# A change to a kernel

A Trainium2 kernel in raw Bass. Each change is traced through the code before it is run; then its result is given, and at the end why.

## The inputs

The reference program's inputs, by name, type and shape:

~~~text
L0_attn_x: float32 [2, 1024, 128]
L0_attn_w_down_q: float32 [64, 128]
L0_attn_w_down_kv: float32 [64, 128]
L0_attn_w_up_q: float32 [1024, 64]
L0_attn_w_up_k: float32 [1024, 64]
L0_attn_w_up_v: float32 [1024, 64]
L0_attn_w_out: float32 [128, 1024]
L0_attn_ln_scale: float32 [128]
L0_attn_ln_bias: float32 [128]
L0_ffn_gate_w: float32 [128, 8]
L0_ffn_gate_b: float32 [8]
L0_ffn_w1: float32 [8, 128, 512]
L0_ffn_b1: float32 [8, 512]
L0_ffn_w2: float32 [8, 512, 128]
L0_ffn_b2: float32 [8, 128]
L0_c: float32 [2, 128]
L0_wmod: float32 [128, 768]
~~~

## The kernel

This version passes the check below. Parts that the changes do not touch are left out, as marked.

~~~python
from contextlib import ExitStack
import numpy as np
import concourse.bass as bass
from concourse import mybir
ALU = mybir.AluOpType
ACT = mybir.ActivationFunctionType
AX = mybir.AxisListType
F32 = mybir.dt.float32
F32R = mybir.dt.float32r
I32 = mybir.dt.int32
P = 128
B, S, D = 2, 1024, 128
H, DH, LAT = 16, 64, 64
NT = B * S // P
TB = S // P
HP = H // 2
NPAIR = B * HP
HALF = 512
QUART = 256
NSTEP = 2 * TB
NGRP = NSTEP // 2
NMAX = 2 * TB
E, F = 8, 512
NSL = TB + E - 1
GS = 3
# ... lines 26 to 36 left out
def build(nc, t, out):
    ctx = ExitStack()
    with ctx:
# ... lines 40 to 45 left out
        x_sb = sb("x_sb", [P, NT, D])
        h0 = sb("h0", [P, NT, D])
        hn = sb("hn", [P, NT, D])
        hT = sb("hT", [P, B * S])
        cq = sb("cq", [P, B * S], F32R)
        ck = sb("ck", [P, B * S], F32R)
# ... lines 52 to 54 left out
        wmod_sb = sb("wmod_sb", [P, 6 * D])
        wd_sb = sb("wd_sb", [P, 2, 2 * LAT])
        c_col = sb("c_col", [P, B])
        c_e = sb("c_e", [P, 3, B])
        c_rep = sb("c_rep", [P, B, P])
        mod = sb("mod", [P, B, 6, D])
        lns = sb("lns", [P, 2])
        bst = sb("bst", [P, NT, 6])
        mv = sb("mv", [P, NT, 2])
        sd = sb("sd", [P, 2, NT])
        shift = sb("shift", [P, TB])
        rot = sb("rot", [P, 2, S])
# ... lines 67 to 70 left out
        tmp = sb("tmp", [P, HALF])
        q_hi = sb("q_hi", [P, 3, S], F32R)
        q_lo = sb("q_lo", [P, 3, S], F32R)
        k_hi = sb("k_hi", [P, 3, S], F32R)
        k_lo = sb("k_lo", [P, 3, S], F32R)
        hi_of, lo_of = (q_hi, k_hi), (q_lo, k_lo)
        one_row = sb("one_row", [P, P], F32R)
        neg_row = sb("neg_row", [P, 2, S], F32R)
        probs = sb("probs", [P, 4, 2, HALF])
        acc = sb("acc", [P, 2, 2, HALF])
        mx = sb("mx", [P, 2, 2, TB])
        nm = sb("nm", [P, 2, 2, 4], F32R)
        den = sb("den", [P, HALF])
        denc = sb("denc", [P, 2, 2, 4])
        rc = sb("rc", [P, 2, 2, 4])
        rr = sb("rr", [P, 2, HALF])
        ou = sb("ou", [P, 2, HALF])
        h2T = sb("h2T", [P, S])
        w_first = sb("w_first", [P, WROW])
        moe = sb("moe", [P, 4 * GS + 2, D])
        hid_sb = sb("hid_sb", [P, 2, HALF])
        rt_sb = sb("rt_sb", [P, 12, TB * E])
        rd_dram = nc.dram_tensor("rd_dram", [2, 2, HALF], F32, kind="Internal").ap()
        xs_dram = [nc.dram_tensor(f"xs_dram{b}", [NSL * P, D], F32, kind="Internal").ap() for b in range(B)]
        ys_dram = [nc.dram_tensor(f"ys_dram{b}", [NSL * P, D], F32, kind="Internal").ap() for b in range(B)]
        flat = lambda a: a.rearrange("p a n -> p (a n)")
        p_flat = probs[:].rearrange("p s h n -> p (s h n)")
        wuv_sb = w_first[0:64, 0:H * LAT].rearrange("p (h l) -> p h l", h=H)
        wo_sb = p_flat[0:64, 0:H * D].rearrange("p (h d) -> p h d", h=H)
        g_tmp, g_abs = [probs[:, 2 + n, 0, :].rearrange("p (b m d) -> p b m d", b=B, m=2) for n in range(2)]
# ... lines 101 to 106 stand in the diff
              + [hT[:, 0:WROW]])
        w1_sb = [x[:, 0:F] for x in wb]
        w2_sb = [x[:, F:2 * F] for x in wb]
        b1_sb = [x[:, 2 * F:2 * F + F // P] for x in wb]
        b2_sb = [x[:, WROW - D:WROW] for x in wb]
        xs = moe[:, 0:2 * GS, :].rearrange("p (g t) d -> p g t d", g=2)
        ys = moe[:, 2 * GS:4 * GS, :].rearrange("p (g t) d -> p g t d", g=2)
        xT = [moe[:, 4 * GS + n, :] for n in range(2)]
        hid = [hid_sb[:, n, :] for n in range(2)]
        rt = [rt_sb[:], wmod_sb[:].rearrange("p (a n) -> p a n", a=12)]
        gw_sb = sb("gw_sb", [P, E])
        gb_sb = sb("gb_sb", [P, E])
        zero = sb("zero", [P, D])
        tri = sb("tri", [P, P])
        ones_sq = sb("ones_sq", [P, P])
        half_neg = sb("half_neg", [P, TB])
# ... lines 123 to 130 left out
        slot = sb("slot", [P, NT], I32)
        eid = sb("eid", [P, B * NSL], I32)
        ps_s = pb("ps_s", (P, 4, HALF))
        ps_m = pb("ps_m", (P, 2, HALF))
        ps_o = pb("ps_o")
        ps_x = pb("ps_x")
        signals = {
            "cond_exp": "exp(-c) is there (scalar)",
            "cond_wide": "silu(c) as equal columns (vector)",
            "mod_product": "a part of the modulations is in PSUM (tensor)",
            "mod_copied": "and in SBUF (scalar)",
            "mod_scales": "1 is added to the scales (vector)",
            "gates": "the gates are kept away from zero (vector)",
            "residual": "a batch's x has its gated first block input (gpsimd)",
            "g_product": "half of the folded output weights is in PSUM (tensor)",
# ... lines 146 to 153 stand in the diff
            "tile_norm_1": "the same for batch 1 (scalar)",
            "features_T": "four tiles transposed (tensor)",
# ... lines 156 to 162 stand in the diff
            "tables": "gpsimd's constants",
            "pool_step": "gpsimd's steps that read each other",
            "vector_step": "vector's steps that read each other",
            "weights_split": "a step of the split of a pair's up projections (gpsimd)",
            "up_product": "a part of q or k and its swapped twin are in PSUM (tensor)",
            "turned": "a product with cos or sin (vector)",
            "rotated": "their sum: a part of the rotated q or k, in PSUM (vector)",
            "upper": "its upper bits (scalar)",
            "lower": "its lower bits; its banks are free (vector)",
            "up_copied": "pair 1: a part and its twin are in SBUF (scalar)",
            "pool_turned": "pair 1: a product with cos or sin (gpsimd)",
            "pool_rotated": "pair 1: their sum (gpsimd)",
            "pool_upper": "pair 1: its upper bits (scalar)",
            "pool_lower": "pair 1: its lower bits (gpsimd)",
            "max_product": "both heads' scores of 128 queries for the maxima (tensor)",
            "max_reduced": "their rows' maxima (vector)",
            "max_row": "both heads' maxima of half the queries, negated (vector)",
            "scores": "both heads' scores of a step, less the maximum (tensor)",
            "probs": "their probabilities (scalar)",
            "sums": "values times a step's probabilities, both heads (tensor)",
            "added": "a step is in the sums of probabilities (gpsimd)",
            "added_last": "the same for head 1 of the last pair's second half (vector)",
# ... lines 185 to 187 left out
            "sums_copied": "latent sums of half a pair are in SBUF (scalar)",
            "divided": "and divided (vector)",
            "out_product": "half a pair's share of the output (tensor)",
            "out_added": "and added to x (vector)",
            "var2_ready": "variances after the attention (vector)",
            "inv2_ready": "their inverse roots (gpsimd)",
            "norm2": "a batch's second block input (vector)",
            "norm2_T": "half of it transposed (tensor)",
            "norm2_features": "and in SBUF (scalar)",
            "logit_product": "a batch's logits (tensor)",
            "logits": "biased, less their maximum (vector)",
            "logit_exp": "their exponentials (scalar)",
# ... lines 200 to 213 left out
        c_in, wmod_in, lns_in, down_in, rot_in, vo_in, gatew_in = [
            sem(n) for n in ("c_in", "wmod_in", "lns_in", "down_in", "rot_in", "vo_in", "gatew_in")]
        x_in = [sem(f"x_in{b}") for b in range(B)]
# ... lines 217 to 229 left out
        def n_add(p, st):
            half, kt = divmod(st, TB)
            return 2 * (TB - 1) * p + (TB - 1) * half + max(kt, 1)
        def n_add_last(st):
            return max(st - TB, 1)
        def wait_adds(eng, p, st):
            eng.wait_ge(s["added"], n_add(p, st))
# ... lines 237 to 246 left out
        def lowers(q):
            return (s["pool_lower"], 4) if q == 1 else (s["lower"], all_units(q))
        def all_units(q):
            return n_unit(q, 3 if q < 2 else 7)
        def unit_columns(q, u):
            if q < 2:
                w, half = WIDE_UNITS[u]
                return w, slice(half * HALF, (half + 1) * HALF)
            w, quarter = UNITS[u]
            return w, slice(quarter * QUART, (quarter + 1) * QUART)
# ... lines 257 to 265 left out
        def rows(h):
            return slice(64 * h, 64 * h + 64)
        T_H2, T_CN = 6, 9
        T_BANK = [ps_s[:, 0, :], ps_s[:, 1, :], ps_m[:, 0, :], ps_m[:, 1, :]]
        C_BANK = [ps_s[:, 2, :], ps_s[:, 3, :], ps_s[:, 0, :], ps_s[:, 1, :],
                  ps_m[:, 0, :], ps_m[:, 1, :], ps_o[:], ps_x[:]]
        V_BANK = [ps_m[:, 0, :], ps_m[:, 0, :]]
        U_BANKS = [(ps_s[:, 0, :], ps_s[:, 1, :]), (ps_s[:, 2, :], ps_s[:, 3, :]), (ps_m[:, 0, :], ps_m[:, 1, :]), (ps_o[:], ps_x[:])]
        def unit_banks(q, u):
            return U_BANKS[u] if q < 2 else (ps_x[:, 0:QUART], ps_x[:, QUART:HALF])
        def max_banks(q, n):
            return ps_s[:, 2 * (n % 2):2 * (n % 2) + 2, :] if q == 0 else ps_m[:]
        @block.tensor
        def _(pe):
            pe.wait_ge(s["cond_wide"], 1)
            pe.wait_ge(wmod_in, 16)
            for b in range(B):
# ... lines 283 to 296 stand in the diff
                    ins = nc.tensor.transpose(T_BANK[g][:, n * P:(n + 1) * P], hn[:, 4 * g + n, :], ident[:])
                ins.then_inc(s["features_T"], 1)
            def latent(n):
                b, half, w = n // 4, n % 4 // 2, n % 2
                pe.wait_ge(s["features"], 2 * b + half + 1)
                nc.tensor.matmul(C_BANK[n], wd_sb[:, w, :], hT[:, b * S + half * HALF:b * S + (half + 1) * HALF],
                                 start=True, stop=True).then_inc(s["latent_product"], 1)
            def values(b):
                for n in range(TB):
                    k = TB * b + n
                    ins = nc.tensor.matmul(V_BANK[b][:, n * LAT:(n + 1) * LAT], hT[:, k * P:(k + 1) * P],
                                           wd_sb[:, 1, 0:LAT], start=True, stop=True)
                ins.then_inc(s["value_product"], 1)
            def up(q, u):
# ... lines 311 to 325 stand in the diff
                    for n, m in enumerate((wh, wl)):
                        ins = nc.tensor.matmul(bank, m[:, q % 2, w, twin, :], src, start=(n == 0), stop=(n == 1))
                ins.then_inc(s["up_product"], 1)
            def maxima(q, n):
# ... lines 330 to 334 left out
                bank = max_banks(q, n)
                for h in range(2):
                    ins = nc.tensor.matmul(bank[:, h, :], q_hi[rows(h), q % 3, qt * P:(qt + 1) * P],
                                           k_hi[rows(h), q % 3, kh * HALF:(kh + 1) * HALF], start=True, stop=True)
                ins.then_inc(s["max_product"], 1)
            def score(p, st):
                half, kt = divmod(st, TB)
# ... lines 342 to 349 left out
                kc, qc = slice(kt * P, (kt + 1) * P), slice(half * HALF, (half + 1) * HALF)
                bank = [ps_s[:, 2 * (st % 2) + h, :] for h in range(2)]
                for h in range(2):
                    nc.tensor.matmul(bank[h], k_hi[rows(h), p % 3, kc], q_hi[rows(h), p % 3, qc], start=True, stop=False)
                for h in range(2):
                    nc.tensor.matmul(bank[h], k_lo[rows(h), p % 3, kc], q_hi[rows(h), p % 3, qc], start=False, stop=False)
                for h in range(2):
                    nc.tensor.matmul(bank[h], k_hi[rows(h), p % 3, kc], q_lo[rows(h), p % 3, qc], start=False, stop=False)
                for h in range(2):
                    ins = nc.tensor.matmul(bank[h], one_row[rows(h), :], neg_row[rows(h), p % 2, qc], start=False, stop=True)
                ins.then_inc(s["scores"], 1)
            def pv(p, st):
                half, kt = divmod(st, TB)
# ... lines 363 to 365 left out
                for h in range(2):
                    ins = nc.tensor.matmul(ps_o[64 * h:64 * h + 64, :], c_all[:, (p // HP) * TB + kt, :], probs[:, st % 4, h, :],
                                           start=(kt == 0), stop=(kt == TB - 1))
                ins.then_inc(s["sums"], 1)
            def denominators(p, half, bank):
                wait_adds(pe, p, TB * half + TB - 1)
                for h in range(2):
                    ins = nc.tensor.matmul(bank[64 * h:64 * h + 64, :], ones[:], acc[:, half, h, :], start=True, stop=True)
                ins.then_inc(s["den_product"], 1)
            def outputs(p, half, bank):
                pe.wait_ge(s["divided"], n_part(p, half))
                if p % HP == 0 and half == 0:
                    pe.wait_ge(s["g_gated"], p // HP + 1)
                for n in range(4):
                    ins = nc.tensor.matmul(bank[:, n * P:(n + 1) * P], ou[:, half, n * P:(n + 1) * P],
                                           g_all[:, p // HP, p % HP, :], start=True, stop=True)
                ins.then_inc(s["out_product"], 1)
            pe.wait_ge(s["tables"], 1)
            pe.wait_ge(down_in, 16)
            for g in range(2):
                pe.wait_ge(s["mod_copied"], g + 1)
                transposed(g)
# ... lines 388 to 397 stand in the diff
                maxima(0, n)
                if n == 1:
                    up(1, 2)
                    up(1, 3)
# ... lines 402 to 408 left out
                    latent(5)
                if n == 8:
                    pe.wait_ge(s["up_copied"], 4)
# ... lines 412 to 418 stand in the diff
                pe.wait_ge(s["norm2"], b + 1)
                for g in range(2):
                    for n in range(4):
                        ins = nc.tensor.transpose(ps_m[:, g, n * P:(n + 1) * P], h2[:, TB * b + 4 * g + n, :], ident[:])
                    ins.then_inc(s["norm2_T"], 1)
            def logits(b):
                pe.wait_ge(s["norm2_features"], 2 * b + 2)
                for n in range(TB):
                    ins = nc.tensor.matmul(ps_m[:, 0, n * E:(n + 1) * E], h2T[:, n * P:(n + 1) * P], gw_sb[:],
                                           start=True, stop=True)
                ins.then_inc(s["logit_product"], 1)
            def counts_before(b):
                pe.wait_ge(s["counts"], b + 1)
                last_tile = rt[b][:, 9, :].rearrange("p (e t) -> p e t", e=E)[:, :, TB - 1]
                nc.tensor.matmul(ps_m[:, 1, 0:E], tri[:], last_tile, start=True, stop=True)
                nc.tensor.matmul(ps_m[:, 1, E:2 * E], ones_sq[:], last_tile, start=True, stop=True).then_inc(s["counts_before"], 1)
            for p in range(NPAIR):
                for g in range(NGRP):
# ... lines 437 to 450 left out
                    if p + 2 <= LAST:
                        up(p + 2, g)
# ... lines 453 to 473 left out
            def slots_T(i, k):
# ... lines 475 to 478 left out
                nc.tensor.transpose(ps_s[:, 2, 0:P], xs[:, g % 2, i % GS, :], ident[:]).then_inc(s["slots_T"], 1)
            def up_e(i, k):
# ... lines 481 to 483 left out
                for c in range(4):
                    ins = nc.tensor.matmul(ps_s[:, i % 2, c * P:(c + 1) * P], w1_sb[i][:, c * P:(c + 1) * P], xT[i % 2],
                                           start=True, stop=True)
                ins.then_inc(s["hidden_product"], 1)
            def down_e(i, k):
                pe.wait_ge(s["hidden"], k + 1)
                ge(pe, s["y_copied"], k)
                for c in range(4):
                    ins = nc.tensor.matmul(ps_s[:, 3, 0:D], hid[i % 2][:, c * P:(c + 1) * P],
# ... lines 493 to 505 left out
            pe.wait_ge(s["probs"], NSTEP * NPAIR)
# ... lines 507 to 517 left out
            down_e(2 * GS - 1, NG * GS - 1)
        @block.scalar
        def _(act):
            act.wait_ge(c_in, 16)
# ... lines 522 to 528 stand in the diff
                dst = mod[:, n // 2, 3 * (n % 2):3 * (n % 2) + 3, :].rearrange("p a d -> p (a d)")
                nc.scalar.copy(dst, ps_s[:, n, 0:3 * D]).then_inc(s["mod_copied"], 1)
            def normalised(dst, src, n):
                act.wait_ge(s["inv_ready"], n + 1)
                for k in range(TB, NT):
                    ins = nc.scalar.activation(dst[:, k, :], src[:, k, :], ACT.Identity, bias=shift[:, k - TB:k - TB + 1],
                                               scale=sd[:, 0, k:k + 1])
# ... lines 536 to 546 stand in the diff
                act.wait_ge(s["features_T"], g + 1)
                nc.scalar.activation(hT[:, g * HALF:(g + 1) * HALF], T_BANK[g], ACT.Identity,
                                     bias=lns[:, 1:2], scale=lns[:, 0:1]).then_inc(s["features"], 1)
            def latent_upper(n):
                half, w = divmod(n % 4, 2)
# ... lines 552 to 557 stand in the diff
            def upper(q, u):
                w, c = unit_columns(q, u)
                act.wait_ge(s["rotated"], n_unit(q, u))
                if q >= 3:
                    act.wait_ge(s["scores"], n_step(q - 3, NSTEP - 1))
                nc.scalar.copy(hi_of[w][:, q % 3, c], unit_banks(q, u)[0]).then_inc(s["upper"], 1)
            def expo(p, st):
                act.wait_ge(s["scores"], n_step(p, st))
                n = n_step(p, st) - 4
                if n > 0:
                    act.wait_ge(s["sums"], n)
                    wait_adds(act, *divmod(n - 1, NSTEP))
                nc.scalar.activation(probs[:, st % 4, :, :], ps_s[:, 2 * (st % 2):2 * (st % 2) + 2, :], ACT.Exp,
                                     scale=SCALE).then_inc(s["probs"], 1)
            def o_out(p, half):
                act.wait_ge(s["sums"], NSTEP * p + TB * half + TB)
                ge(act, s["out_product"], n_part(p, half) - 2)
                nc.scalar.copy(ou[:, half, :], ps_o[:]).then_inc(s["sums_copied"], 1)
            def den_out(p, half, bank):
                act.wait_ge(s["den_product"], n_part(p, half))
                ge(act, den_cols_in, 32 * (2 * p + half))
                nc.scalar.copy(den[:], bank).then_inc(s["den_read"], 1)
            features(0)
# ... lines 581 to 588 stand in the diff
                    act.wait_ge(s["pool_lower"], u - 1)
                straight, swapped = unit_banks(1, u)
                nc.scalar.copy(turn_a[u % 2], straight)
                nc.scalar.copy(turn_b[u % 2], swapped).then_inc(s["up_copied"], 1)
            def upper_1(u):
# ... lines 594 to 618 stand in the diff
                    nc.scalar.copy(h2T[:, g * HALF:(g + 1) * HALF], ps_m[:, g, :]).then_inc(s["norm2_features"], 1)
            def exp_logits(b):
                act.wait_ge(s["logits"], b + 1)
                nc.scalar.activation(rt[b][:, 1, :], rt[b][:, 0, :], ACT.Exp).then_inc(s["logit_exp"], 1)
            for p in range(NPAIR):
                for g in range(NGRP):
                    if g == 0 and p > 0:
                        den_out(p - 1, 0, ps_s[:, 2, :])
                    if g == 4 and p > 0:
                        den_out(p - 1, 1, ps_s[:, 2, :])
# ... lines 629 to 645 left out
            def hidden(i, k):
                act.wait_ge(s["hidden_product"], k + 1)
                ge(act, s["y_product"], k - 1)
                for c in range(4):
                    ins = nc.scalar.activation(hid[i % 2][:, c * P:(c + 1) * P], ps_s[:, i % 2, c * P:(c + 1) * P], ACT.Relu,
                                               bias=b1_sb[i][:, c:c + 1])
                ins.then_inc(s["hidden"], 1)
            def slots_out(i, k):
                act.wait_ge(s["slots_T"], k + 1)
                ge(act, s["hidden_product"], k - 1)
                nc.scalar.copy(xT[i % 2], ps_s[:, 2, 0:P]).then_inc(s["slots_in"], 1)
            def y_out(i, k):
                act.wait_ge(s["y_product"], k + 1)
                ge(act, group_out[i // GS], 16 * (k // (2 * GS)))
                nc.scalar.copy(ys[:, i // GS, i % GS, :], ps_s[:, 3, 0:D]).then_inc(s["y_copied"], 1)
# ... lines 661 to 675 left out
        def _(pool):
            V = nc.gpsimd
            V.memset(ident[:], 0.0).then_inc(s["pool_step"], 1)
            pool.wait_ge(s["pool_step"], 1)
# ... lines 680 to 682 left out
            V.memset(half_neg[:], -0.5)
            V.memset(again[:], 1.0).then_inc(s["pool_step"], 1)
            V.memset(zero[:], 0.0).then_inc(s["pool_step"], 1)
            pool.wait_ge(s["pool_step"], 3)
# ... lines 687 to 693 left out
            def split(q):
                pool.wait_ge(up_in, 16 * (q + 1))
                if q >= 2:
                    pool.wait_ge(s["up_product"], n_up(q - 2, 3 if q < 4 else 7))
                tiles = lambda a: a.rearrange("p w a c -> p (w a) c")
                hi, lo, whole = tiles(wh[:, q % 2, :, :, :]), tiles(wl[:, q % 2, :, :, :]), tiles(wu[:])
                one = ones_sq[:].unsqueeze(1).to_broadcast([P, 4, P])
# ... lines 701 to 706 stand in the diff
            def gated(b):
                pool.wait_ge(s["g_copied"], 2)
                pool.wait_ge(s["value_product"], b + 1)
                V.tensor_tensor(g_all[:, b, :, :], g_raw.rearrange("p (j d) -> p j d", d=D),
                                mod[:, b, 2:3, :].to_broadcast([P, HP, D]), ALU.mult).then_inc(s["g_gated"], 1)
            def residual(b, step):
                tb = slice(b * TB, (b + 1) * TB)
                if step == 0:
                    pool.wait_ge(s["tile_norm_1" if b else "tile_norm"], TB)
                    V.tensor_tensor(h0[:, tb, :], h0[:, tb, :], wide(b, 2), ALU.mult).then_inc(s["residual"], 1)
# ... lines 717 to 730 stand in the diff
                    pool.wait_ge(s["norm1"], 1)
                    pool.wait_ge(s["mod_scales"], 1)
# ... lines 733 to 747 stand in the diff
                if u == 0:
                    pool.wait_ge(rot_in, 32)
                pool.wait_ge(s["up_copied"], u + 1)
                V.tensor_tensor(a, a, cos_sb[:, c], ALU.mult).then_inc(s["pool_turned"], 1)
                V.tensor_tensor(b, b, sin_sb[:, c], ALU.mult).then_inc(s["pool_turned"], 1)
                pool.wait_ge(s["pool_turned"], 2 * u + 2)
                V.tensor_tensor(a, a, b, ALU.add).then_inc(s["pool_rotated"], 1)
            def lower_1(u):
                w, c = unit_columns(1, u)
                pool.wait_ge(s["pool_upper"], u + 1)
                V.tensor_tensor(lo_of[w][:, 1, c], turn_a[u % 2], hi_of[w][:, 1, c].bitcast(F32),
                                ALU.subtract).then_inc(s["pool_lower"], 1)
            turn_1(0)
# ... lines 761 to 767 stand in the diff
                pool.wait_ge(s["probs"], n_step(p, st))
                heads = slice(0, 1) if p == LAST and half else slice(0, 2)
                if kt == 1:
                    first = probs[:, (st - 1) % 4, heads, :]
                    ge(pool, s["den_product"], n_part(p, half) - 2)
                else:
                    first = acc[:, half, heads, :]
                    pool.wait_ge(s["added"], n_add(p, st) - 1)
                V.tensor_tensor(acc[:, half, heads, :], first, probs[:, st % 4, heads, :], ALU.add).then_inc(s["added"], 1)
            def inverse_root(b):
                v = sd[:, 0, b * TB:(b + 1) * TB]
                pool.wait_ge(s["var2_ready"], b + 1)
                V.tensor_tensor(v, v, half_neg[:], ALU.pow).then_inc(s["inv2_ready"], 1)
# ... lines 781 to 787 left out
            for p in range(NPAIR):
                for st in range(NSTEP):
                    if st % TB:
                        add(p, st)
                    if p == LAST - 1 and st == 9:
# ... lines 793 to 802 stand in the diff
                y = ys[:, i // GS, i % GS, :]
                V.tensor_tensor(y, y, b2_sb[i], ALU.add).then_inc(s["y_biased"], 1)
            scatter(0)
# ... lines 806 to 820 left out
        def _(dve):
            seq = [0]
            V = nc.vector
            def then(ins):
                seq[0] += 1
                ins.then_inc(s["vector_step"], 1)
                dve.wait_ge(s["vector_step"], seq[0])
# ... lines 828 to 832 left out
            def statistics(src, tiles):
                for k in tiles:
                    ins = V.bn_stats(bst[:, k, :], src[:, k, :])
                then(ins)
                for k in tiles:
                    ins = V.bn_aggr(mv[:, k, :], bst[:, k, :])
                then(ins)
                ts = slice(tiles[0], tiles[-1] + 1)
                V.tensor_scalar_add(sd[:, 0, ts], mv[:, ts, 1], EPS).then_inc(s["var_ready"], 1)
            def inverse(tiles, n):
# ... lines 843 to 848 stand in the diff
                                          ALU.subtract, ALU.mult)
                    if dst is hn:
                        ins.then_inc(s["tile_norm"], 1)
                return ins
            T0, T1 = range(0, TB), range(TB, NT)
            dve.wait_ge(s["cond_exp"], 1)
            dve.wait_ge(c_in, 16)
            then(V.tensor_scalar_add(c_e[:, 1, :], c_e[:, 0, :], 1.0))
            then(V.reciprocal(c_e[:, 2, :], c_e[:, 1, :]))
            then(V.tensor_tensor(c_e[:, 0, :], c_e[:, 2, :], c_col[:], ALU.mult))
            for b in range(B):
                ins = V.tensor_copy(c_rep[:, b, :], c_e[:, 0, b:b + 1].to_broadcast([P, P]))
            ins.then_inc(s["cond_wide"], 1)
# ... lines 862 to 879 stand in the diff
                dst = (cq, ck)[w][64:128, c]
                dve.wait_ge(s["latent_hi"], n + 1)
                V.tensor_tensor(dst, C_BANK[n][64:128, :], dst.bitcast(F32), ALU.subtract).then_inc(s["latent_lo"], 1)
            def turn(q, u):
# ... lines 884 to 887 left out
                V.tensor_tensor(straight, straight, cos_sb[:, c], ALU.mult).then_inc(s["turned"], 1)
                part = tmp[:, 0:c.stop - c.start]
                ge(dve, s["rotated"], n - 1)
                V.tensor_tensor(part, swapped, sin_sb[:, c], ALU.mult).then_inc(s["turned"], 1)
                dve.wait_ge(s["turned"], 2 * n)
                V.tensor_tensor(straight, straight, part, ALU.add).then_inc(s["rotated"], 1)
            def lower(q, u):
                w, c = unit_columns(q, u)
                dve.wait_ge(s["upper"], n_unit(q, u))
                V.tensor_tensor(lo_of[w][:, q % 3, c], unit_banks(q, u)[0], hi_of[w][:, q % 3, c].bitcast(F32),
                                ALU.subtract).then_inc(s["lower"], 1)
# ... lines 899 to 902 left out
                V.reduce_max(mx[:, :, kh, qt], max_banks(q, n), AX.X).then_inc(s["max_reduced"], 1)
            def neg_max(q, half):
                dve.wait_ge(s["max_reduced"], NMAX * q + TB * (half + 1))
# ... lines 906 to 922 stand in the diff
                turn(0, u)
                lower(0, u - 1)
# ... lines 925 to 936 stand in the diff
                V.reciprocal(rc[:, half, :, :], denc[:, half, :, :]).then_inc(s["inverses"], 1)
            def divide(p, half):
                dve.wait_ge(inv_in, 32 * (2 * p + half + 1))
                dve.wait_ge(s["sums_copied"], 2 * p + half + 1)
                V.tensor_tensor(ou[:, half, :], ou[:, half, :], rr[:, half, :], ALU.mult).then_inc(s["divided"], 1)
            def out_add(p, half, bank):
                dve.wait_ge(s["out_product"], n_part(p, half))
                if p % HP == 0 and half == 0:
                    dve.wait_ge(s["residual"], 2 * (p // HP) + 2)
                k = (p // HP) * TB + 4 * half
                xt = x_sb[:, k:k + 4, :]
                V.tensor_tensor(xt, xt, bank.rearrange("p (t d) -> p t d", d=D), ALU.add).then_inc(s["out_added"], 1)
            def add_head1(st):
                half, kt = divmod(st, TB)
# ... lines 951 to 957 left out
                V.tensor_tensor(acc[:, half, 1, :], first, probs[:, st % 4, 1, :], ALU.add).then_inc(s["added_last"], 1)
            def block_stats(tiles):
                for k in tiles:
                    ins = V.bn_stats(bst[:, k, :], x_sb[:, k, :])
                then(ins)
            def block_norm(b):
                tiles, ts = range(b * TB, (b + 1) * TB), slice(b * TB, (b + 1) * TB)
                for k in tiles:
                    ins = V.bn_aggr(mv[:, k, :], bst[:, k, :])
                then(ins)
                V.tensor_scalar_add(sd[:, 0, ts], mv[:, ts, 1], EPS).then_inc(s["var2_ready"], 1)
            def block_out(b):
                ts = slice(b * TB, (b + 1) * TB)
                wide = lambda m: mod[:, b, m:m + 1, :].to_broadcast([P, TB, D])
# ... lines 972 to 977 left out
                V.tensor_tensor(h2[:, ts, :], h2[:, ts, :], wide(3), ALU.add).then_inc(s["norm2"], 1)
# ... lines 979 to 983 left out
            def judge(b):
# ... lines 985 to 991 left out
                V.tensor_tensor(r[0], r[2], tok(rs[:, 0, :]), ALU.subtract).then_inc(s["logits"], 1)
            def choose(b):
# ... lines 994 to 1021 left out
                V.tensor_tensor_scan(count, again[:], one_hot, 0.0, ALU.mult, ALU.add).then_inc(s["counts"], 1)
# ... lines 1023 to 1096 left out
            dve.wait_ge(s["sums"], NSTEP * NPAIR)
            V.tensor_tensor(ou[:, 1, :], ps_o[:], rr[:, 1, :], ALU.mult).then_inc(s["divided"], 1)
            for half in range(2):
                out_add(p, half, ps_x[:])
                dve.wait_ge(s["out_added"], n_part(p, half))
                block_stats(T1[4 * half:4 * half + 4])
# ... lines 1103 to 1108 left out
            def slots_out(i, k):
                dve.wait_ge(s["slots_T"], k + 1)
                dve.wait_ge(s["hidden_product"], k - 1)
                V.tensor_copy(xT[i % 2], ps_s[:, 2, 0:P]).then_inc(s["slots_in"], 1)
            def y_out(i, k):
                dve.wait_ge(s["y_product"], k + 1)
                ge(dve, group_out[i // GS], 16 * (k // (2 * GS)))
                V.tensor_tensor(ys[:, i // GS, i % GS, :], ps_s[:, 3, 0:D], b2_sb[i], ALU.add).then_inc(s["y_copied"], 1)
# ... lines 1117 to 1127 left out
            for g, (n0, n1) in enumerate(PARTS):
                ts = slice(n0, n1)
                dve.wait_ge(gathered[g], 16 * (n1 - n0))
                then(V.tensor_tensor(yg[:, ts, :], yg[:, ts, :],
                                     mod[:, n0 // TB, 5:6, :].to_broadcast([P, n1 - n0, D]), ALU.mult))
# ... lines 1133 to 1148 stand in the diff
            def max_rows(q, half):
                sp.wait_ge(s["max_row"], 2 * q + half + 1)
                if q >= 2:
                    sp.wait_ge(s["scores"], n_step(q - 2, TB * half + TB - 1))
                for h in range(2):
                    for n in range(4):
                        row = neg_row[64 * h:64 * h + 1, q % 2, half * HALF + n * P:half * HALF + (n + 1) * P]
# ... lines 1156 to 1164 left out
                sp.dma_start(rd_dram[half].rearrange("h (p f) -> p h f", f=4), rc[:, half, :, :]).then_inc(inv_out, 16)
            def inv_spread(p, half):
                sp.wait_ge(inv_out, 16 * (2 * p + half + 1))
# ... lines 1168 to 1176 stand in the diff
            sp.wait_ge(s["tables"], 2)
            for b in range(B):
                sp.dma_start(xs_dram[b].rearrange("(t p) d -> p t d", p=P),
                             zero[:].unsqueeze(1).to_broadcast([P, NSL, D])).then_inc(zeros_out, 16)
# ... lines 1181 to 1203 left out
            def expert_data(g, par, i):
                k = g * GS + i
                by_pool = g - 2 < NA
                if k == 2:
                    sp.wait_ge(s["sums"], NSTEP * NPAIR)
                    wait_adds(sp, LAST, NSTEP - 1)
# ... lines 1210 to 1238 left out
            for g, (n0, n1) in enumerate(PARTS):
                sp.wait_ge(s["done"], g + 1)
                sp.dma_start(out[n0 * P:n1 * P, :].rearrange("(t p) d -> p t d", p=P),
                             x_sb[:, n0:n1, :]).then_inc(result_out, 16)
# ... lines 1243 to 1250 left out
def layout(i):
    def up(w):
        w = np.asarray(w).reshape(HP, 2, DH // 2, 2, LAT).transpose(0, 4, 1, 3, 2)
        w = np.stack([w, w[:, :, :, ::-1]], 2).reshape(HP, LAT, 2, P)
        return np.concatenate([w, w], 1)
# ... lines 1256 to 1285 left out
~~~

## The check

Each version is built for the chip and then run in the instruction-level simulator with its race detector on. The run must end, and the outputs must be finite and agree with the reference within bounds. A version can fail by a data race, a semaphore race, a deadlock, NaN or inf, wrong values, a read of memory that it has not written, or a refusal by the build. The simulator fills memory that was never written with NaN and refuses most reads of bytes that still belong to an earlier tile.

## Change 1, to the kernel above

~~~diff
--- before.py
+++ after.py
@@ -101,6 +101,8 @@
         g_raw = w_first[:, 0:HP * D]
         turn_a = [hid_sb[:, n, :] for n in range(2)]
         turn_b = [h2T[:, n * HALF:(n + 1) * HALF] for n in range(2)]
+        latent_raw = [moe[:].rearrange("p a d -> p (a d)")[64:128, n * HALF:(n + 1) * HALF] for n in range(3)]
+        latent_raw.append(rt_sb[:].rearrange("p a d -> p (a d)")[64:128, 0:HALF])
         g_all = hT[:].rearrange("p (b j d) -> p b j d", b=B, d=D)
         h2, xw, yg = hn, h0, hn
         wb = ([w_first[:], flat(rot[:])[:, 0:WROW]] + [p_flat[:, n * WROW:(n + 1) * WROW] for n in range(3)]
@@ -146,8 +148,9 @@
             "g_copied": "and in SBUF (scalar)",
             "g_gated": "one batch's, times its gate (gpsimd)",
             "var_ready": "variances of a batch's tokens, before the attention (vector)",
-            "dev_ready": "the roots of batch 0's (scalar)",
-            "inv_ready": "the inverse roots of batch 1's (gpsimd)",
+            "dev_ready": "their roots (scalar)",
+            "inv_ready": "the inverse roots of batch 1's and its shifts (vector)",
+            "norm0": "batch 0's x is normalised (vector)",
             "norm1": "batch 1's x is normalised (scalar)",
             "modulated": "a step of batch 1's modulation (gpsimd)",
             "tile_norm": "a tile's second normalisation, batch 0 (vector)",
@@ -156,7 +159,8 @@
             "features": "and scaled and biased in SBUF (scalar)",
             "latent_product": "a part of the latents (tensor)",
             "latent_hi": "its upper bits (scalar)",
-            "latent_lo": "its lower bits (vector)",
+            "latent_lo": "its lower bits (batch 0: vector, batch 1: gpsimd)",
+            "latent_copied": "batch 1: the whole of it is in SBUF (scalar)",
             "value_product": "a batch's latents with tokens on partitions (tensor)",
             "values": "and in SBUF (scalar)",
             "constants": "vector's constants",
@@ -283,14 +287,15 @@
                 for n in range(2):
                     nc.tensor.matmul(ps_s[:, 2 * b + n, 0:3 * D], c_rep[:, b, :], wmod_sb[:, n * 3 * D:(n + 1) * 3 * D],
                                      start=True, stop=True).then_inc(s["mod_product"], 1)
-            pe.wait_ge(vo_in, 32)
-            for n, bank in enumerate((ps_m[:, 1, :], ps_o[:])):
-                for j in range(4):
-                    for h in range(2):
-                        head = 2 * (4 * n + j) + h
-                        ins = nc.tensor.matmul(bank[64 * h:64 * h + 64, j * P:(j + 1) * P], wuv_sb[:, head, :],
-                                               wo_sb[:, head, :], start=True, stop=True)
-                ins.then_inc(s["g_product"], 1)
+            def folded():
+                pe.wait_ge(vo_in, 32)
+                for n, bank in enumerate((ps_m[:, 1, :], ps_o[:])):
+                    for j in range(4):
+                        for h in range(2):
+                            head = 2 * (4 * n + j) + h
+                            ins = nc.tensor.matmul(bank[64 * h:64 * h + 64, j * P:(j + 1) * P], wuv_sb[:, head, :],
+                                                   wo_sb[:, head, :], start=True, stop=True)
+                    ins.then_inc(s["g_product"], 1)
             def transposed(g):
                 for n in range(4):
                     pe.wait_ge(s["tile_norm_1" if g >= 2 else "tile_norm"], 4 * (g % 2) + n + 1)
@@ -311,15 +316,19 @@
                 w, c = unit_columns(q, u)
                 if u == 0:
                     pe.wait_ge(s["weights_split"], 2 * (q + 1))
+                if q == 0 and u == 0:
+                    pe.wait_ge(s["latent_lo"], 4)
                 if q == 0 and u == 2:
                     pe.wait_ge(s["values"], 1)
                     pe.wait_ge(s["g_copied"], 2)
                 if q == 1:
                     pe.wait_ge(s["lower"], n_unit(0, u))
                 if q == 2 and u == 0:
-                    pe.wait_ge(s["latent_lo"], 8)
+                    pe.wait_ge(s["latent_copied"], 4)
                 elif q >= 2:
                     pe.wait_ge(s["lower"], n_unit(q, u) - 1)
+                if q == HP and u == 0:
+                    pe.wait_ge(s["latent_lo"], 8)
                 b = q // HP
                 src = (cq, ck)[w][:, b * S + c.start:b * S + c.stop]
                 for twin, bank in enumerate(unit_banks(q, u)):
@@ -388,10 +397,12 @@
             pe.wait_ge(s["mod_copied"], 4)
             for n in range(4):
                 latent(n)
+            up(0, 0)
+            up(0, 1)
             values(0)
-            pe.wait_ge(s["latent_lo"], 4)
-            for u in range(4):
-                up(0, u)
+            folded()
+            up(0, 2)
+            up(0, 3)
             up(1, 0)
             up(1, 1)
             for n in range(NMAX):
@@ -412,7 +423,7 @@
                     latent(6)
                     latent(7)
                 if n == 11:
-                    pe.wait_ge(s["latent_lo"], 6)
+                    pe.wait_ge(s["latent_copied"], 2)
                     values(1)
             pe.wait_ge(s["values"], 2)
             def h2_features(b):
@@ -522,7 +533,8 @@
             nc.scalar.activation(c_e[:, 0, :], c_col[:], ACT.Exp, scale=-1.0).then_inc(s["cond_exp"], 1)
             def root(n):
                 act.wait_ge(s["var_ready"], n)
-                nc.scalar.activation(sd[:, 1, 0:TB], sd[:, 0, 0:TB], ACT.Sqrt).then_inc(s["dev_ready"], 1)
+                ts = slice(0, TB) if n <= 2 else slice(TB, NT)
+                nc.scalar.activation(sd[:, 1, ts], sd[:, 0, ts], ACT.Sqrt).then_inc(s["dev_ready"], 1)
             root(1)
             for n in range(4):
                 act.wait_ge(s["mod_product"], n + 1)
@@ -536,11 +548,11 @@
                     if n:
                         ins.then_inc(s["tile_norm_1"], 1)
                 return ins
-            normalised(h0, x_sb, 0).then_inc(s["norm1"], 1)
-            root(3)
-            for n, bank in enumerate((ps_m[:, 1, :], ps_o[:])):
-                act.wait_ge(s["g_product"], n + 1)
-                nc.scalar.copy(g_raw[:, n * HALF:(n + 1) * HALF], bank).then_inc(s["g_copied"], 1)
+            root(2)
+            def folded_out():
+                for n, bank in enumerate((ps_m[:, 1, :], ps_o[:])):
+                    act.wait_ge(s["g_product"], n + 1)
+                    nc.scalar.copy(g_raw[:, n * HALF:(n + 1) * HALF], bank).then_inc(s["g_copied"], 1)
             def features(g):
                 if g == 0:
                     act.wait_ge(lns_in, 16)
@@ -552,6 +564,8 @@
                 c = (n // 4) * S + half * HALF
                 act.wait_ge(s["latent_product"], n + 1)
                 nc.scalar.copy((cq, ck)[w][:, c:c + HALF], C_BANK[n]).then_inc(s["latent_hi"], 1)
+                if n >= 4:
+                    nc.scalar.copy(latent_raw[n - 4], C_BANK[n][64:128, :]).then_inc(s["latent_copied"], 1)
             def values_out(b):
                 act.wait_ge(s["value_product"], b + 1)
                 nc.scalar.copy(c_all[:, TB * b:TB * b + TB, :].rearrange("p a l -> p (a l)"), V_BANK[b]).then_inc(s["values"], 1)
@@ -581,8 +595,6 @@
             features(1)
             for n in range(4):
                 latent_upper(n)
-            values_out(0)
-            normalised(hn, h0, 1)
             def up_copy(u):
                 act.wait_ge(s["up_product"], n_unit(1, u))
                 if u >= 2:
@@ -594,25 +606,29 @@
                 w, c = unit_columns(1, u)
                 act.wait_ge(s["pool_rotated"], u + 1)
                 nc.scalar.copy(hi_of[w][:, 1, c], turn_a[u % 2]).then_inc(s["pool_upper"], 1)
+            root(3)
+            values_out(0)
+            folded_out()
             upper(0, 0)
             upper(0, 1)
+            normalised(h0, x_sb, 0).then_inc(s["norm1"], 1)
             up_copy(0)
             upper(0, 2)
             up_copy(1)
             upper(0, 3)
             upper_1(0)
+            upper_1(1)
             up_copy(2)
+            root(4)
+            normalised(hn, h0, 1)
             features(2)
             features(3)
-            upper_1(1)
             up_copy(3)
-            latent_upper(4)
-            latent_upper(5)
             upper_1(2)
-            latent_upper(6)
-            latent_upper(7)
+            for n in range(4, 8):
+                latent_upper(n)
+            upper_1(3)
             values_out(1)
-            upper_1(3)
             def h2T_out(b):
                 for g in range(2):
                     act.wait_ge(s["norm2_T"], 2 * b + g + 1)
@@ -701,6 +717,7 @@
                 V.tensor_tensor(hi, whole, one, ALU.mult).then_inc(s["weights_split"], 1)
                 pool.wait_ge(s["weights_split"], 2 * q + 1)
                 V.tensor_tensor(lo, whole, hi.bitcast(F32), ALU.subtract).then_inc(s["weights_split"], 1)
+            pool.wait_ge(s["norm0"], 1)
             split(0)
             def wide(b, m):
                 return mod[:, b, m:m + 1, :].to_broadcast([P, TB, D])
@@ -717,14 +734,6 @@
                 else:
                     pool.wait_ge(s["residual"], 2 * b + 1)
                     V.tensor_tensor(x_sb[:, tb, :], x_sb[:, tb, :], h0[:, tb, :], ALU.add).then_inc(s["residual"], 1)
-            def inverse_first(n):
-                v = sd[:, 0, TB:NT]
-                pool.wait_ge(s["var_ready"], 2 * n + 2)
-                V.tensor_tensor(v, v, half_neg[:], ALU.pow).then_inc(s["pool_step"], 1)
-                pool.wait_ge(s["pool_step"], 2 * n + 4)
-                V.tensor_tensor(shift[:], mv[:, TB:NT, 0], v, ALU.mult).then_inc(s["pool_step"], 1)
-                pool.wait_ge(s["pool_step"], 2 * n + 5)
-                V.tensor_scalar(shift[:], shift[:], -1.0, None, ALU.mult).then_inc(s["inv_ready"], 1)
             def modulate(step):
                 hb = h0[:, TB:NT, :]
                 if step == 0:
@@ -733,15 +742,16 @@
                 else:
                     pool.wait_ge(s["modulated"], 1)
                 V.tensor_tensor(hb, hb, wide(1, 1 - step), (ALU.mult, ALU.add)[step]).then_inc(s["modulated"], 1)
-            inverse_first(0)
+            pool.wait_ge(s["tile_norm"], TB)
             split(1)
             modulate(0)
             modulate(1)
-            inverse_first(1)
-            pool.wait_ge(s["gates"], 1)
-            residual(0, 0)
-            residual(0, 1)
-            split(2)
+            def latent_lower(n):
+                half, w = divmod(n % 4, 2)
+                c = slice((n // 4) * S + half * HALF, (n // 4) * S + (half + 1) * HALF)
+                dst = (cq, ck)[w][64:128, c]
+                pool.wait_ge(s["latent_copied"], n - 3)
+                V.tensor_tensor(dst, latent_raw[n - 4], dst.bitcast(F32), ALU.subtract).then_inc(s["latent_lo"], 1)
             def turn_1(u):
                 w, c = unit_columns(1, u)
                 a, b = turn_a[u % 2], turn_b[u % 2]
@@ -761,7 +771,9 @@
             for u in range(1, 4):
                 turn_1(u)
                 lower_1(u - 1)
+            split(2)
             lower_1(3)
+            pool.wait_ge(s["gates"], 1)
             gated(0)
             def add(p, st):
                 half, kt = divmod(st, TB)
@@ -793,10 +805,12 @@
                         inverse_root(0)
                     if st == TB and p + 3 <= LAST:
                         split(p + 3)
-                    if st == 0 and p in (1, 2):
-                        residual(1, p - 1)
-                    if st == 0 and p == 3:
+                    if st == 0 and p < 4:
+                        residual(p // 2, p % 2)
+                    if st == 0 and p == 4:
                         gated(1)
+                    if st == 0 and 1 <= p <= 4:
+                        latent_lower(p + 3)
             def add_b2(k):
                 i = k % (2 * GS)
                 pool.wait_ge(s["y_copied"], k + 1)
@@ -843,6 +857,9 @@
                 ts = slice(tiles[0], tiles[-1] + 1)
                 dve.wait_ge(s["dev_ready"], n)
                 then(V.reciprocal(sd[:, 0, ts], sd[:, 1, ts]))
+                if n >= 3:
+                    V.scalar_tensor_tensor(out=shift[:], in0=mv[:, ts, 0], scalar=-1.0, in1=sd[:, 0, ts],
+                                           op0=ALU.mult, op1=ALU.mult).then_inc(s["inv_ready"], 1)
             def normalise(dst, src, tiles):
                 for k in tiles:
                     ins = V.tensor_scalar(dst[:, k, :], src[:, k, :], mv[:, k, 0:1], sd[:, 0, k:k + 1],
@@ -862,18 +879,18 @@
             dve.wait_ge(x_in[0], 32)
             statistics(x_sb, T0)
             inverse(T0, 1)
-            then(normalise(h0, x_sb, T0))
-            dve.wait_ge(x_in[1], 32)
-            statistics(x_sb, T1)
-            dve.wait_ge(s["mod_copied"], 4)
-            V.tensor_scalar_add(mod[:, :, 1:5:3, :], mod[:, :, 1:5:3, :], 1.0).then_inc(s["mod_scales"], 1)
-            dve.wait_ge(s["mod_scales"], 1)
+            normalise(h0, x_sb, T0).then_inc(s["norm0"], 1)
+            dve.wait_ge(s["norm0"], 1)
+            dve.wait_ge(s["mod_product"], 1)
             hb = h0[:, 0:TB, :]
-            then(V.tensor_tensor(hb, hb, mod[:, 0, 1:2, :].to_broadcast([P, TB, D]), ALU.mult))
-            then(V.tensor_tensor(hb, hb, mod[:, 0, 0:1, :].to_broadcast([P, TB, D]), ALU.add))
+            mod_now = lambda m: ps_s[:, 0:1, m * D:(m + 1) * D].to_broadcast([P, TB, D])
+            then(V.scalar_tensor_tensor(out=hb, in0=mod_now(1), scalar=1.0, in1=hb, op0=ALU.add, op1=ALU.mult))
+            then(V.tensor_tensor(hb, hb, mod_now(0), ALU.add))
             statistics(h0, T0)
             inverse(T0, 2)
             normalise(hn, h0, T0)
+            dve.wait_ge(x_in[1], 32)
+            statistics(x_sb, T1)
             def latent_lower(n):
                 half, w = divmod(n % 4, 2)
                 c = slice((n // 4) * S + half * HALF, (n // 4) * S + (half + 1) * HALF)
@@ -906,17 +923,17 @@
                 ge(dve, row_placed[half], 128 * q)
                 V.tensor_reduce(nm[:, half, :, :], mx[:, :, :, 4 * half:4 * half + 4].rearrange("p h k t -> p h t k"),
                                 AX.X, ALU.max, negate=True).then_inc(s["max_row"], 1)
+            for n in range(4):
+                latent_lower(n)
+            inverse(T1, 3)
+            dve.wait_ge(s["mod_copied"], 4)
+            V.tensor_scalar_add(mod[:, :, 1:5:3, :], mod[:, :, 1:5:3, :], 1.0).then_inc(s["mod_scales"], 1)
             gates = mod[:, :, 2:6:3, :]
             then(V.tensor_scalar(g_tmp, gates, 0.0, 2.0, ALU.is_ge, ALU.mult))
             then(V.tensor_scalar(g_abs, gates, -1.0, 0.25, ALU.mult, ALU.max))
             then(V.tensor_tensor(gates, gates, g_abs, ALU.max))
             V.scalar_tensor_tensor(out=gates, in0=g_tmp, scalar=-1.0, in1=gates,
                                    op0=ALU.add, op1=ALU.mult).then_inc(s["gates"], 1)
-            dve.wait_ge(s["modulated"], 2)
-            dve.wait_ge(s["norm1"], 1)
-            statistics(h0, T1)
-            for n in range(4):
-                latent_lower(n)
             dve.wait_ge(rot_in, 32)
             turn(0, 0)
             for u in range(1, 4):
@@ -925,12 +942,14 @@
             lower(0, 3)
             for n in range(8):
                 reduce_max(0, n)
+                if n == 1:
+                    dve.wait_ge(s["modulated"], 2)
+                    statistics(h0, T1)
+                if n == 3:
+                    inverse(T1, 4)
             neg_max(0, 0)
             for n in range(8, NMAX):
                 reduce_max(0, n)
-                if n in (9, 11):
-                    latent_lower(n - 5)
-                    latent_lower(n - 4)
             neg_max(0, 1)
             def recip(p, half):
                 dve.wait_ge(den_cols_in, 32 * (2 * p + half + 1))
@@ -1133,16 +1152,6 @@
                 V.tensor_tensor(x_sb[:, ts, :], x_sb[:, ts, :], yg[:, ts, :], ALU.add).then_inc(s["done"], 1)
         @block.sync
         def _(sp):
-            sp.dma_start(c_col[:], t["c_t"]).then_inc(c_in, 16)
-            for g in range(4):
-                sp.dma_start(x_sb[:, 4 * g:4 * g + 4, :],
-                             t["x"][4 * g * P:4 * (g + 1) * P, :].rearrange("(t p) d -> p t d", p=P)).then_inc(x_in[g // 2], 16)
-                if g == 1:
-                    sp.dma_start(wmod_sb[:], t["wmod"]).then_inc(wmod_in, 16)
-            sp.dma_start(wuv_sb, t["wuv"]).then_inc(vo_in, 16)
-            sp.dma_start(wo_sb, t["wo"]).then_inc(vo_in, 16)
-            sp.dma_start(lns[:], t["lns"]).then_inc(lns_in, 16)
-            sp.dma_start(wd_sb[:], t["wd"]).then_inc(down_in, 16)
             def weights(q):
                 ge(sp, s["weights_split"], 2 * q)
                 sp.dma_start(wu[:], t["wqk"][q % HP]).then_inc(up_in, 16)
@@ -1168,9 +1177,22 @@
                 for h in range(2):
                     sp.dma_start(rr[64 * h:64 * h + 64, half, :],
                                  rd_dram[half, h:h + 1, :].to_broadcast([64, HALF])).then_inc(inv_in, 16)
+            def tokens(g):
+                sp.dma_start(x_sb[:, 4 * g:4 * g + 4, :],
+                             t["x"][4 * g * P:4 * (g + 1) * P, :].rearrange("(t p) d -> p t d", p=P)).then_inc(x_in[g // 2], 16)
+            sp.dma_start(c_col[:], t["c_t"]).then_inc(c_in, 16)
+            tokens(0)
+            tokens(1)
+            sp.dma_start(wmod_sb[:], t["wmod"]).then_inc(wmod_in, 16)
             weights(0)
+            sp.dma_start(lns[:], t["lns"]).then_inc(lns_in, 16)
+            sp.dma_start(wd_sb[:], t["wd"]).then_inc(down_in, 16)
+            tokens(2)
+            tokens(3)
             sp.dma_start(cos_sb, t["cos"]).then_inc(rot_in, 16)
             sp.dma_start(sin_sb, t["sin"]).then_inc(rot_in, 16)
+            sp.dma_start(wuv_sb, t["wuv"]).then_inc(vo_in, 16)
+            sp.dma_start(wo_sb, t["wo"]).then_inc(vo_in, 16)
             weights(1)
             sp.dma_start(gw_sb[:], t["gate_w"]).then_inc(gatew_in, 16)
             sp.dma_start(gb_sb[:], t["gate_b"].to_broadcast([P, E])).then_inc(gatew_in, 16)
~~~

### Trace

1. The diff in order.
- Adds `latent_raw`: three 512-column pieces of `moe` and one of `rt_sb`, partitions 64 to 127.
- Signal texts change; `norm0` and `latent_copied` are new.
- PE: the folded product becomes `folded()`, after `values(0)`. `up(0,0)` waits `latent_lo` 4, `up(2,0)` waits `latent_copied` 4, `up(8,0)` waits `latent_lo` 8, `values(1)` waits `latent_copied` 2.
- ACT: `root(1..4)`, later `folded_out`, reordered `normalised`, `upper`, `up_copy`; second copies in `latent_upper(4..7)`.
- Pool: `inverse_first` goes; `latent_lower(4..7)` comes; `split(2)`, `residual` and `gated` move.
- DVE: modulation read from `ps_s` bank 0, `shift` computed, statistics of batch 1 moved into the maxima.
- SP: load order.

2. `latent_raw` space. `moe` has (4*3+2)*128 = 1792 columns, and 3*512 = 1536 fit. `rt_sb` has 12*64 = 768, and 512 fit. Who else holds them? Printed users of `moe` are the expert steps, and `rt[0]` serves batch 0's routing; `latent_lower(7)` reads on pool at p = 4, before pair 7 ends batch 0. ACT writes them under `latent_copied`, and pool waits n - 3 = 1..4.
Pool reads no PSUM here: both inputs are SBUF, as GpSimd requires. The `dst` upper bits come from the ACT copy just before the counted one; the Trainium skill calls ScalarE's queue strict FIFO. Ordered.

3. `latent_lo` has two incrementers. Could pool help meet PE's wait for 4? Pool's first increment needs `latent_copied` 1, hence PE's `latent(4)`, which PE issues after `up(0,0)` has passed that wait. Value 4 is therefore all vector, and 8 is all of both.

4. Roots. `statistics` runs x T0, h0 T0, x T1, h0 T1, so `var_ready` is 1, 2, 3, 4. `root(n)` takes T0 for n <= 2, else T1; `inverse(T0,1)`, `(T0,2)`, `(T1,3)`, `(T1,4)` match. `shift` = mean * -1 * inverse, [P,8] all through, and `inv_ready` 1 and 2 match `normalised(...,0)` and `(...,1)`.
Does the second `shift` or `sd` overwrite the first under ACT's reads? `statistics(h0,T1)` follows `dve.wait_ge(s["modulated"], 2)`, which follows `norm1`, the end of those reads. That overwrite is covered.

5. Modulation from PSUM. `mod_product` 1 is b=0, n=0, `ps_s` bank 0, columns 0:384, that is m = 0, 1, 2; `mod_now(1)` plus 1.0 times `hb`, then `mod_now(0)` added, is the old formula. One PSUM tensor input per instruction is legal on VectorE. PE next overwrites bank 0 in `transposed(0)`, which waits `tile_norm` 1, issued after the `then` waits of both reads.
Is any unordered access left? ACT copies the same bank into `mod` on `mod_product` 1, and nothing orders that read against DVE's. No bytes change, so neither result depends on order. However, the Trainium skill's PSUM page says that ScalarE-read with VectorE-read on one bank and quadrant also collides on the chip. Whether the detector counts two reads is not shown. This stays open as the main risk.

6. Banks on PE. `up(0,0)` writes `ps_s` 0 and 1, the `C_BANK` of latents 2 and 3; `up(0,1)` writes 2 and 3. `latent_lo` 4 ends every read. `values(0)` uses `ps_m` 0, `folded` uses `ps_m` 1 and `ps_o`; `up(0,2)` waits `values` 1 and `g_copied` 2. Latents 4 to 7 use `ps_m` 0, 1, `ps_o`, `ps_x`; the second ACT copy is their last read, so `latent_copied` 2 frees `ps_m` 0 for `values(1)` and 4 frees `ps_x` for `up(2,0)`.

7. `g_raw` lies over `wuv_sb`. `folded_out` n=0 writes columns 0:512 while PE may run n=1, which reads heads 8 to 15, columns 512 to 1023. `wo_sb` ends at 2048 of `p_flat`, and `g_tmp` starts there. The late DMA of `wo_sb` touches neither.

8. Cycles in the prologue. ACT: `root(3)`, `values_out(0)`, `folded_out`, `upper(0,0)`, `upper(0,1)`, then `normalised`. DVE: `latent_lower(0..3)`, `inverse(T1,3)`, gates, `turn`. `root(3)` precedes ACT's wait on DVE's turns, so `inverse(T1,3)` is fed. Pool's `modulate` sits before `turn_1(0)`, and `norm1` comes before `up_copy(0)`.
`up_copy(2)` waits `pool_lower` 1: `lower_1(0)` needs `up_copied` 2 and `upper_1(0)`, both earlier on ACT. `up_copy(3)` waits `pool_lower` 2: `lower_1(1)` needs `upper_1(1)` and `up_copied` 3, also earlier.

9. `root(4)` waits `var_ready` 4, after `reduce_max(0,1)`; `inverse(T1,4)` comes after `reduce_max(0,3)`. PE's `transposed(2)` therefore must not precede `maxima(0,3)`. Its place is in left-out lines; the printed tail, n == 8 waiting `up_copied` 4 and n == 11 for `values(1)`, fits. By n == 8, `up_copy(3)` needs only `features(3)` and `pool_lower` 2. No printed cycle.

10. Removed pool waits. `inverse_first` used `pool_step` from 3 up, and no printed later wait counts on its four increments. `split(2)` lands before `lower_1(3)`; it needs `up_in` 48 and q = 0's products, already issued. The `gates` wait still precedes `gated(0)` and every `residual`.

11. Residuals. At st = 0, p = 0..3 give `residual(0,0)`, `(0,1)`, `(1,0)`, `(1,1)`. `out_add(0,0)` waits 2, met when pool enters pair 1; pool's pair 0 needs pair 0's probabilities and, for `split(3)`, `up_in` 64 and q = 1's products, and `den_out(0,0)` shows that output work starting in pair 1. Pair 8 needs 4, met at p = 3. `gated(1)` at p = 4 precedes p = 8; `latent_lo` 8 comes at p = 4, before `up(8,0)` in pair 6.

12. Loads. SP's `weights(1)` waits `weights_split` 2, which needs `norm0` and the first loads only. `x_in` still reaches 32 per batch.

13. Weighing. No certain fault appears. The riskiest new access is DVE's read of `ps_s` bank 0; against overwriting it is closed by `tile_norm`, and against ACT's concurrent read it is a read beside a read. The likeliest outcome is a pass; next come a bank conflict there, then a deadlock through the unseen place of `transposed(2)`.

Verdict before the run: it passes the check (chance of passing: 74 in 100).

### Result

The version failed with a data race.

~~~text
PsumBankConflict: PSUM bank conflict (core 0): DVE READ(ps_s) and the earlier Activation READ(ps_s) both use PSUM bank 0, partitions 0-31, and nothing orders them: the earlier instruction is Activation instruction #3 and engine DVE is only synchronized with Activation instructions through #2.
Prior Instruction I-5799 : ACT TensorCopy wait:S[s_mod_product]>=1 out=[dt.float32@mod_set:[[1536, 128], [1, 384]]] in=[dt.float32@ps_s_set:[[2048, 128], [1, 384]]]  update:S[s_mod_copied]++1
Current Instruction I-8715 : DVE TensorScalarPtr wait:S[s_mod_product]>=1 out=[dt.float32@h0_set:[[2048, 128], [1, 1024]]] in=[dt.float32@ps_s_set+128:[[2048, 128], [0, 8], [1, 128]], 1, dt.float32@h0_set:[[2048, 128], [1, 1024]]] op0=AluOpType.add reverse0=False op1=AluOpType.mult reverse1=False apply_transpose=False is_tensor_scalar_addr=False is_scalar_tensor_tensor=True is_tensor_tensor_scan=False negate_second_output=False  update:S[s_vector_step]++1
~~~

## Trying a fix

Step 5 found this fault: DVE I-8715 and ACT I-5799 both read `ps_s` bank 0 after `s_mod_product` 1. DVE knows Activation through #2 only; the copy is #3. Waiting for `mod_copied` 1, that copy's own increment, orders them and keeps the PSUM operand.

~~~diff
--- before.py
+++ after.py
@@ -882,5 +882,5 @@
             normalise(h0, x_sb, T0).then_inc(s["norm0"], 1)
             dve.wait_ge(s["norm0"], 1)
-            dve.wait_ge(s["mod_product"], 1)
+            dve.wait_ge(s["mod_copied"], 1)
             hb = h0[:, 0:TB, :]
             mod_now = lambda m: ps_s[:, 0:1, m * D:(m + 1) * D].to_broadcast([P, TB, D])
~~~

Count 1 of `mod_copied` comes only from the copy of bank 0, which itself waited for the product, so both modulation reads follow the PE write and the ACT read. The copy needs `root(1)`, fed before DVE waits, so no cycle arises. PE still waits for `tile_norm` before overwriting. What remains is a second fault hidden behind the first: the unseen place of `transposed(2)`, or an unseen wait on `pool_step`. Chance of passing: 77 in 100.

The patched version failed with a data race.

~~~text
RaceCondition: Serialization hazard (Pool instruction with Q7 core 4 reading SBUF partitions 64-79 then Pool instruction with Q7 core 0 reading SBUF partitions 64-79): the earlier instruction is Pool instruction #59 and engine Pool is only synchronized with Pool instructions through #57 when the current instruction issues; two Q7 cores both reading, or both writing, the same 16 SBUF partitions at the same time can corrupt data and hang the Pool engine (seen on trn2 hardware). Make the Pool engine wait for the earlier instruction's completion before it issues the current one.
Earlier instruction:
I-7818 :  PL TensorTensor wait:S[s_residual]>=1 out=[dt.float32@x_sb_set:[[2048, 128], [1, 1024]]] in=[dt.float32@x_sb_set:[[2048, 128], [1, 1024]], dt.float32@h0_set:[[2048, 128], [1, 1024]]] op=AluOpType.add  update:S[s_residual]++1
Current instruction:
[cut]
~~~

### A second try, on top of the first

The run shows the first fault gone; it had hidden this one. The earlier instruction I-7818, Pool #59, waits for `s_residual` 1 and adds `h0` into batch 0 of `x_sb`: `residual(0, 1)`, issued at p = 1. The current instruction is cut. In program order `latent_lower(4)` follows, and its operands start at partition 64. Q7 cores are counted from there, so core 0 reads partitions 64-79, which core 4 reads in #59; Pool is synchronized only through #57. The call `latent_lower(p + 3)` set this off. The same slip stands behind `gated(1)` at p = 4, and behind each `latent_lower`, before `add(p, 1)`. A repair needs waits on both sides of all four calls; only these calls start at partition 64 in printed Pool code.

~~~diff
--- before.py
+++ after.py
@@ -811,5 +811,7 @@
                         gated(1)
                     if st == 0 and 1 <= p <= 4:
+                        pool.wait_ge(s["residual" if p < 4 else "g_gated"], p + 1 if p < 4 else 2)
                         latent_lower(p + 3)
+                        pool.wait_ge(s["latent_lo"], p + 4)
             def add_b2(k):
                 i = k % (2 * GS)
~~~

For p = 1 to 3 the calls so far leave `residual` at p + 1; at p = 4 `gated(1)` brings `g_gated` to 2. Each core works in order, so that completion covers the adds before it. Afterwards `latent_lo` is p + 4: four from vector, the rest from pool. Every wait counts work already issued, so no cycle arises. A hidden fault later in the kernel, such as the reuse of `moe` or `rt_sb`, is the remaining risk. Chance of passing: 82 in 100.

The patched version passed the check.

The run confirms the patched version under the check; it was not run on a chip. The first hunk had been run alone and removed its message; the second hunk's two waits were run only together. Both faults are cured by real order. Given up are DVE's read of bank 0 beside ACT's copy, and the overlap of Q7 cores around four `latent_lower` calls; the change otherwise stands.

## Why change 1 failed

The first rule is in the message and in the Trainium skill's PSUM page: two engines on one bank and quadrant need order, reads included; on a chip overlapping readers mostly get wrong data. Before, DVE read `mod` in SBUF after `mod_copied` 4. The second rule is the second message's: two Q7 cores must not both read, or both write, the same 16 partitions at the same time. Before, DVE did all of `latent_lower`, and no printed pool operand started at partition 64.

The trace in hindsight. Step 5 had the pair and kept it open as the main risk, but for a wrong reason gave it too little weight. It wrote "No bytes change, so neither result depends on order". That is false by the very page it cites next: colliding readers mostly get wrong data. That the checker's rule for two reads was not shown is true, but that page counts reads against reads among the collisions, and the two waits on `mod_product` 1 were printed. Step 13 repeated the slip with "a read beside a read" and forecast a pass.

The second fault was missed altogether. Step 2's "Ordered" tested ACT against pool, and step 11 counted `residual`, `gated(1)` and `latent_lo` without asking which partitions neighbouring pool instructions start from. The slice `[64:128, c]` and the calls at p = 1 to 4 were printed; counting the cores from the start partition would have shown it.

The deadlock over `transposed(2)` that step 13 feared did not occur: the patched version ran to its end.

To carry over. When a change moves an engine's read from an SBUF copy to the PSUM bank behind it, check that the read is ordered against the copying engine's read of that bank, since on trn2 two reads by different engines at the same time in one bank and quadrant collide as well. When it moves work to pool, check the start partition of its operands against the pool instructions before and after it, and where two cores could both read or both write the same 16 partitions, make pool wait for the earlier instruction's completion.
